# A change to a kernel

A Trainium2 kernel in raw Bass. Each change is traced through the code before it is run; then its result is given, and at the end why.

## The inputs

From the reference program:

~~~python
kernel_name = 'mk_early_fusion_embed_d4_tok_img256_r4_bb0d10'
~~~

The reference program's inputs, by name, type and shape:

~~~text
x: float32 [128, 1, 224, 224]
x_txt: int32 [128, 128]
L0_tok_W: float32 [7, 64]
L0_tok_b: float32 [64]
L0_txt_emb: float32 [12500, 64]
L0_attn_Wq: float32 [64, 64]
L0_attn_Wk: float32 [64, 64]
L0_attn_Wv: float32 [64, 64]
L0_ffn_gate_w: float32 [64, 16]
L0_ffn_gate_b: float32 [16]
L0_ffn_w1: float32 [16, 64, 128]
L0_ffn_b1: float32 [16, 128]
L0_ffn_w2: float32 [16, 128, 64]
L0_ffn_b2: float32 [16, 64]
L0_ffn_gamma: float32 [64]
L0_ffn_beta: float32 [64]
L1_attn_Wqkv: float32 [64, 192]
L1_attn_Wout: float32 [64, 64]
L1_attn_bout: float32 [64]
L1_attn_gamma: float32 [64]
L1_attn_beta: float32 [64]
L1_ffn_route_id: int32 [64]
L1_ffn_Wi: float32 [128, 64]
L1_ffn_bi: float32 [128]
L1_ffn_Wr: float32 [2, 16, 128, 128]
L1_ffn_br: float32 [2, 16, 128]
L1_ffn_Ws: float32 [2, 1, 128, 128]
L1_ffn_bs: float32 [2, 1, 128]
L1_ffn_Wo: float32 [64, 128]
L1_ffn_bo: float32 [64]
L2_attn_Wq: float32 [64, 64]
L2_attn_Wk: float32 [64, 64]
L2_attn_Wv: float32 [64, 64]
L2_ffn_router_w1: float32 [64, 32]
L2_ffn_router_b1: float32 [32]
L2_ffn_router_w2: float32 [32, 6]
L2_ffn_router_b2: float32 [6]
L2_ffn_expert_w1: float32 [6, 64, 64]
L2_ffn_expert_b1: float32 [6, 64]
L2_ffn_expert_w2: float32 [6, 64, 64]
L2_ffn_expert_b2: float32 [6, 64]
L2_ffn_expert_w3: float32 [6, 64, 64]
L2_ffn_expert_b3: float32 [6, 64]
L3_attn_Wq: float32 [64, 64]
L3_attn_bq: float32 [64]
L3_attn_Wk: float32 [64, 64]
L3_attn_bk: float32 [64]
L3_attn_Wv: float32 [64, 64]
L3_attn_bv: float32 [64]
L3_attn_Wo: float32 [64, 64]
L3_attn_bo: float32 [64]
L3_ffn_router_w: float32 [32, 64]
L3_ffn_router_b: float32 [32]
L3_ffn_W1: float32 [32, 64, 16]
L3_ffn_b1: float32 [32, 16]
L3_ffn_W2: float32 [32, 16, 64]
L3_ffn_b2: float32 [32, 64]
~~~

## The kernel

This version passes the check below. Parts that the changes do not touch are left out, as marked.

~~~python
from contextlib import ExitStack
import numpy as np
import concourse.bass as bass
from concourse import mybir
F32 = mybir.dt.float32
BF16 = mybir.dt.bfloat16
I32 = mybir.dt.int32
ALU = mybir.AluOpType
ACT = mybir.ActivationFunctionType
X = mybir.AxisListType.X
P = 128
BATCH, T, D = 128, 192, 64
IMG, TI, TT = 224, 64, 128
HALF = IMG // 2
VOCAB, TAPS = 12500, 5
QN = 2 * T
E0, F0 = 16, 128
E1, F1 = 16, 128
E2, R2 = 6, 32
E3, F3 = 32, 16
HEADS3 = 4
BIG = 1e30
# ... lines 23 to 29 stand in the diff
          ("a1_wq", P), ("a1_wk", P), ("a1_wv", P), ("a1_wo", 8 * P), ("a1_heads", P), ("a1_head", 8),
# ... lines 31 to 37 stand in the diff
          ("a3_wo", P), ("a3_bo", 1), ("a3_heads", 2 * HEADS3),
          ("f3_rw", 2 * D), ("f3_rb", 6 * E3), ("f3_rank", 6 * E3),
          ("f3_w1", 4 * P), ("f3_b1", 4), ("f3_shut", 4 * P), ("f3_w2", 4 * D), ("f3_b2", P)]
def columns(pack):
    at, where = 0, {}
    for name, n in pack:
        where[name] = (at, n)
        at += n
    return where, at
class Chip:
    def __init__(self, nc, quads, hidden, psum, eps):
        self.nc, self.quads, self.hidden, self.psum, self.eps = nc, quads, hidden, psum, eps
        self.operand = {}
        self.semaphores = []
    def semaphore(self, name):
# ... lines 53 to 61 left out
    def bank(self, u, i):
        return self.psum[:, 4 * u + i, :]
    def h_quad(self, q):
        return self.hidden[:, bass.ds(q * QN, QN)]
    def loop(self, eng, body):
        body(0)
        if self.quads > 2:
            with eng.Fori(1, self.quads // 2) as it:
                body(it)
def embedding(chip, images, neighbours):
    nc, op = chip.nc, chip.operand
    group, side = 16, 8
    with ExitStack() as ctx:
        def sb(n, shape, dt=F32):
            return ctx.enter_context(nc.sbuf_tensor(f"emb_{n}", shape, dt))
        def sem(n):
            return chip.semaphore(f"emb_{n}")
# ... lines 79 to 83 left out
        indexed, pool_passed = sem("indexed"), sem("pool_passed")
# ... lines 85 to 92 left out
        def loop(eng, body):
            body(0)
            if chip.quads > 8:
                with eng.Fori(1, chip.quads // 8) as it:
                    body(it)
        def pairs_of(k):
            return chip.hidden[:, bass.ds(k * 8 * T, 8 * T)].rearrange("p (g t) -> p g t", t=T)
        def load(eng, it, half):
            for u in range(2):
                k = 2 * it + u
                if not first(it):
                    eng.wait_ge(rows_done, k - 1)
                some = images[bass.ds(k * group + 8 * half, 8), :, :, :]
                eng.dma_start(image[:, 2 * u + half, :, :],
                              some.rearrange("i o (p a) c -> p (i o) (a c)", a=2)).then_inc(loaded[2 * u + half], 16)
# ... lines 108 to 111 left out
        def _(pool):
            def body(it):
                for u in range(2):
# ... lines 115 to 117 left out
                    pool.sem_inc(pool_passed, 1)
# ... lines 119 to 177 left out
        def _(act):
            def body(it):
                lanes = [(u, 2 * it + u) for u in range(2)]
                load(act, it, 1)
                for u, k in lanes:
                    act.wait_ge(rows_done, k + 1)
                    nc.scalar.activation(by_row[:, u, :, :], chip.psum[0:HALF, 4 * u:4 * u + 2, :],
                                         ACT.Copy).then_inc(by_row_ready, 1)
                for u, k in lanes:
                    act.wait_ge(cols_done, k + 1)
                    nc.scalar.activation(maps[:, u, :, :, :].rearrange("p i r c -> p (i r c)"), chip.bank(u, 2)[0:32, :],
                                         ACT.Copy).then_inc(maps_ready, 1)
                for u, k in lanes:
                    act.wait_ge(weighed, 2 * k + 1)
                    nc.scalar.activation(pairs_of(k)[:, 0:4, TI:T],
                                         chip.bank(u, 3).rearrange("p (g t) -> p g t", t=TT),
                                         ACT.Copy).then_inc(text_act, 1)
            loop(act, body)
        @block.vector
        def _(dve):
            def body(it):
                lanes = [(u, 2 * it + u) for u in range(2)]
                for u, k in lanes:
                    dve.wait_ge(embedded, k + 1)
                    nc.vector.tensor_scalar(pairs_of(k)[:, :, 0:TI].rearrange("p g (r c) -> p g c r", c=side),
                                            chip.bank(u, 0).rearrange("p (c g r) -> p g c r", c=side, g=8),
                                            op["tok_b"], None, ALU.add).then_inc(image_placed, 1)
# ... lines 205 to 209 left out
class Norm:
    def __init__(self, chip, ctx, tag, bank=None):
        nc = chip.nc
        self.chip, self.bank = chip, bank or chip.bank
        self.square = ctx.enter_context(nc.sbuf_tensor(f"{tag}_square", [P, 2, QN], F32))
        self.log = ctx.enter_context(nc.sbuf_tensor(f"{tag}_log", [P, 2, QN], F32))
        self.rstd = ctx.enter_context(nc.sbuf_tensor(f"{tag}_rstd", [P, 2, QN], F32))
        self.centred = chip.semaphore(f"{tag}_centred")
        self.squared = chip.semaphore(f"{tag}_squared")
        self.averaged = chip.semaphore(f"{tag}_averaged")
        self.logged = chip.semaphore(f"{tag}_logged")
        self.rstd_ready = chip.semaphore(f"{tag}_rstd_ready")
        self.ready = chip.semaphore(f"{tag}_ready")
    def centre(self, u, source):
        c = self.chip
        c.nc.tensor.matmul(self.bank(u, 0)[:, 0:QN], c.operand["centre"], source,
                           start=True, stop=True).then_inc(self.centred, 1)
    def squares(self, act, u, q):
        act.wait_ge(self.centred, q + 1)
        self.chip.nc.scalar.activation(self.square[:, u, :], self.bank(u, 0)[:, 0:QN],
                                       ACT.Square).then_inc(self.squared, 1)
    def average(self, pe, u, q):
        c = self.chip
        pe.wait_ge(self.squared, q + 1)
        c.nc.tensor.matmul(self.bank(u, 1)[:, 0:QN], c.operand["mean"], self.square[:, u, :],
                           start=True, stop=True).then_inc(self.averaged, 1)
    def logs(self, act, u, q):
        act.wait_ge(self.averaged, q + 1)
        self.chip.nc.scalar.activation(self.log[:, u, :], self.bank(u, 1)[:, 0:QN], ACT.Ln,
                                       bias=self.chip.eps[:, 0:1]).then_inc(self.logged, 1)
    def powers(self, act, u, q):
        act.wait_ge(self.logged, q + 1)
        self.chip.nc.scalar.activation(self.rstd[:, u, :], self.log[:, u, :], ACT.Exp,
                                       scale=-0.5).then_inc(self.rstd_ready, 1)
    def scale(self, dve, u, q, out):
        dve.wait_ge(self.rstd_ready, q + 1)
        self.chip.nc.vector.tensor_tensor(out, self.bank(u, 0)[:, 0:QN], self.rstd[:, u, :],
                                          ALU.mult).then_inc(self.ready, 1)
def attention(chip, name, score_scale, value_scale):
    nc, op, ident = chip.nc, chip.operand, chip.operand["ident"]
    with ExitStack() as ctx:
        def sb(n, shape, dt=F32):
# ... lines 252 to 447 stand in the diff
        return a.unsqueeze(2).to_broadcast([P, groups, experts])
    source = scores
    for n, (best, hot) in enumerate(((w["best1"], w["hot1"]), (w["best2"], w["hot2"]))):
        step(nc.vector.tensor_reduce(best[:, :], source, X, ALU.max))
        wait()
        step(nc.vector.tensor_tensor(w["equal"][:, :, :], source, wide(best[:, :]), ALU.is_equal))
        wait()
        step(nc.vector.tensor_tensor(w["ranked"][:, :, :], w["equal"][:, :, :], rank, ALU.mult))
        wait()
        step(nc.vector.tensor_reduce(w["first"][:, :], w["ranked"][:, :, :], X, ALU.max))
        wait()
# ... lines 459 to 464 left out
def gates_of_two(chip, dve, step, wait, experts, w, gap_ready, ratio_ready, gates_ready, it, groups=12):
# ... lines 466 to 480 left out
    nc.vector.tensor_tensor(w["gate"][:, :, :], w["gate1"][:, :, :], w["ranked"][:, :, :],
                            ALU.add).then_inc(gates_ready, 1)
    dve.wait_ge(gates_ready, it + 1)
def experts0(chip):
    nc, op = chip.nc, chip.operand
    with ExitStack() as ctx:
        def sb(n, shape, dt=F32):
            return ctx.enter_context(nc.sbuf_tensor(f"f0_{n}", shape, dt))
        def sem(n):
            return chip.semaphore(f"f0_{n}")
        rows = 3 * 2 * E0
        norm = Norm(chip, ctx, "f0_norm", lambda u, i: chip.psum[:, 6 + i, :])
        post = Norm(chip, ctx, "f0_post", lambda u, i: chip.psum[:, 6 + i, :])
        xn = sb("xn", [P, 2, QN])
# ... lines 495 to 501 left out
        parts = sb("parts", [P, 3, 3, 2 * E0], BF16)
# ... lines 503 to 509 left out
        set_up, scored = sem("set_up"), sem("scored")
# ... lines 511 to 522 left out
        yg_ready, h_ready = sem("yg_ready"), sem("h_ready")
        def at_start(q):
            return isinstance(q, int) and q == 0
        def loop(eng, quad):
            def both(it, last):
                for u in range(2):
                    quad(u, 2 * it + u, not (last and u == 1))
# ... lines 530 to 538 left out
        def _(pe):
            def score(u, q):
                pe.wait_ge(norm.ready, q + 1)
                for j in range(3):
                    last = nc.tensor.matmul(chip.psum[:, 7, 2 * E0 * j:2 * E0 * (j + 1)],
                                            xn[:, u, j * P:(j + 1) * P], op["f0_gate_w"], start=True, stop=True)
                last.then_inc(scored, 1)
# ... lines 546 to 552 left out
            def hidden(u, q, e):
# ... lines 554 to 557 left out
                for b in range(2):
                    half = slice(64 * b, 64 * b + 64)
# ... lines 560 to 585 left out
            def quad(u, q, more):
# ... lines 587 to 619 left out
        def _(act):
# ... lines 621 to 628 left out
            def quad(u, q, more):
# ... lines 630 to 670 left out
            nc.vector.tensor_copy(ident_b[:, :], op["ident"]).then_inc(set_up, 1)
# ... lines 672 to 701 left out
            def finish(u, q):
                yield post.scale(dve, u, q, yn[:, u, :])
                dve.wait_ge(post.ready, q + 1)
                yield nc.vector.tensor_scalar(yg[:, u, :], yn[:, u, :], op["f0_gamma"], op["f0_beta"],
                                              ALU.mult, ALU.add).then_inc(yg_ready, 1)
                dve.wait_ge(yg_ready, q + 1)
                yield nc.vector.tensor_tensor(chip.h_quad(q), chip.h_quad(q), yg[:, u, :], ALU.add)
# ... lines 709 to 739 left out
            def quad(u, q, more):
                pool.wait_ge(base_ready, q + 1)
                for e in range(E0):
                    if e:
                        pool.wait_ge(added, E0 * q + e)
                    pool.wait_ge(share_ready[e], q + 1)
                    nc.gpsimd.tensor_tensor(y[:, u, :], y[:, u, :], share[:, e % 2, :], ALU.add).then_inc(added, 1)
            loop(pool, quad)
def linear_attention(chip):
    nc, op, ident = chip.nc, chip.operand, chip.operand["ident"]
    with ExitStack() as ctx:
        def sb(n, shape, dt=F32):
            return ctx.enter_context(nc.sbuf_tensor(f"a1_{n}", shape, dt))
        def sem(n):
            return chip.semaphore(f"a1_{n}")
        norm = Norm(chip, ctx, "a1_norm")
        post = Norm(chip, ctx, "a1_post")
        xn = sb("xn", [P, 2, QN])
        value = sb("value", [P, 2, QN])
        query = sb("query", [P, 2, 3, P])
        peak = sb("peak", [P, 2, 2])
        total = sb("total", [P, 2, 2])
        inverse = sb("inverse", [P, 2, 2])
# ... lines 763 to 771 left out
        cleared = sem("cleared")
        projected, value_ready, query_ready = sem("projected"), sem("value_ready"), sem("query_ready")
        peak_ready, key_ready, inverse_ready = sem("peak_ready"), sem("key_ready"), sem("inverse_ready")
# ... lines 775 to 777 left out
        mixed, y_ready, yg_ready = sem("mixed"), sem("y_ready"), sem("yg_ready")
# ... lines 779 to 920 left out
def routed(chip):
    nc, op = chip.nc, chip.operand
    with ExitStack() as ctx:
        def sb(n, shape, dt=F32):
            return ctx.enter_context(nc.sbuf_tensor(f"f1_{n}", shape, dt))
        def sem(n):
            return chip.semaphore(f"f1_{n}")
        norm = Norm(chip, ctx, "f1_norm")
        xn = sb("xn", [P, 2, QN])
        shared = sb("shared", [P, 2, F1])
        weight = sb("weight", [P, 2, 2, 2, F1])
        bias = sb("bias", [P, 2, 2, 2])
# ... lines 933 to 939 left out
        left, h_ready = sem("left"), sem("h_ready")
# ... lines 941 to 1049 left out
        def sb(n, shape, dt=F32):
            return ctx.enter_context(nc.sbuf_tensor(f"f2_{n}", shape, dt))
        def sem(n):
            return chip.semaphore(f"f2_{n}")
# ... lines 1054 to 1057 left out
        norm = Norm(chip, ctx, "f2_norm", lambda u, i: chip.psum[:, 6 + i, :])
        xn = sb("xn", [P, 2, 2, QN])
# ... lines 1060 to 1063 left out
        top, total, inverse = (sb(n, [P, 12]) for n in ("top", "total", "inverse"))
# ... lines 1065 to 1067 left out
        parts = sb("parts", [P, 6, 3, 2 * E2], BF16)
# ... lines 1069 to 1077 left out
        set_up, routed_done, router_ready, scored = sem("set_up"), sem("routed_done"), sem("router_ready"), sem("scored")
# ... lines 1079 to 1084 left out
        summed, h_ready = sem("summed"), sem("h_ready")
# ... lines 1086 to 1089 left out
            def turn(it, last):
                for parity in range(2):
                    body(2 * it + parity, parity, not (last and parity == 1))
# ... lines 1093 to 1112 left out
            def score(v, q):
                pe.wait_ge(router_ready, q + 1)
                for j in range(3):
                    at = 2 * E2 * (3 * v + j)
                    last = nc.tensor.matmul(chip.psum[:, 6, at:at + 2 * E2], router[:, v, j * P:(j + 1) * P],
                                            op["f2_rw2"][0:2 * R2, :], start=True, stop=True)
                last.then_inc(scored, 1)
# ... lines 1120 to 1271 left out
            nc.vector.tensor_copy(ident_b[:, :], op["ident"]).then_inc(set_up, 1)
# ... lines 1273 to 1369 left out
def heads_attention(chip):
    nc, op, ident = chip.nc, chip.operand, chip.operand["ident"]
    hd = D // HEADS3
    wide = HEADS3 * (P + hd) + 64
    with ExitStack() as ctx:
        def sb(n, shape, dt=F32):
            return ctx.enter_context(nc.sbuf_tensor(f"a3_{n}", shape, dt))
        def sem(n):
            return chip.semaphore(f"a3_{n}")
        square, centred, log, rstd = sb("square", [P, QN]), sb("centred", [P, QN]), sb("log", [P, QN]), sb("rstd", [P, QN])
        xn = sb("xn", [P, 2, QN])
# ... lines 1381 to 1383 left out
        value = sb("value", [P, 2, 2, wide])
        value_z = sb("value_z", [P, 2, 2, wide])
        peak = sb("peak", [P, 2, 3, 2])
        total = sb("total", [P, 2, 3, 2])
        inverse = sb("inverse", [P, 2, 3, 2])
        prob = sb("prob", [P, 2, 3, 2, T])
        even = sb("even", [P, 2, 3, 2, T])
        prob_t = sb("prob_t", [P, 2, 3, QN])
        mix_b = sb("mix_b", [P, QN], BF16)
        mix = sb("mix", [P, QN])
        cleared, pool_passed = sem("cleared"), sem("pool_passed")
        centre_done, centre_kept, average_done, log_ready, rstd_ready, xn_ready = (sem(n) for n in (
            "centre_done", "centre_kept", "average_done", "log_ready", "rstd_ready", "xn_ready"))
        query_done, query_ready, query_b_ready = sem("query_done"), sem("query_ready"), sem("query_b_ready")
        key_done, key_ready, value_done, value_ready = sem("key_done"), sem("key_ready"), sem("value_done"), sem("value_ready")
        heads = range(HEADS3)
        scored, peak_ready, exp_ready, inverse_ready, even_act, even_dve, prob_done, prob_act, prob_dve, mixed = (
            [sem(f"{n}{h}") for h in heads] for n in (
                "scored", "peak_ready", "exp_ready", "inverse_ready", "even_act", "even_dve", "prob_done",
                "prob_act", "prob_dve", "mixed"))
        mix_b_ready, mix_ready, left, h_ready = sem("mix_b_ready"), sem("mix_ready"), sem("left"), sem("h_ready")
        spare = chip.psum[:, 7, 0:QN]
        def scores_of(h):
            at = 3 * (h % 2)
            return chip.psum[:, at:at + 3, 0:QN].rearrange("p c (g t) -> p c g t", t=T)
# ... lines 1409 to 1418 left out
            def both(it, last):
                for u in range(2):
                    quad(u, 2 * it + u, not (last and u == 1), not last)
# ... lines 1422 to 1431 left out
            def centre(q):
                nc.tensor.matmul(spare, op["centre"], chip.h_quad(q), start=True, stop=True).then_inc(centre_done, 1)
            def average(q):
                pe.wait_ge(centre_kept, 2 * q + 2)
                nc.tensor.matmul(spare, op["mean"], square[:, :], start=True, stop=True).then_inc(average_done, 1)
# ... lines 1437 to 1442 left out
            def values(u, q):
                pe.wait_ge(key_ready, q + 1)
                for s in range(3):
                    last = nc.tensor.matmul(spare[:, s * P:(s + 1) * P], xn[:, u, s * P:(s + 1) * P],
                                            op["a3_wv"], start=True, stop=True)
                last.then_inc(value_done, 1)
# ... lines 1449 to 1545 left out
            def deviation(q):
                act.wait_ge(average_done, q + 1)
                nc.scalar.activation(log[:, :], spare, ACT.Ln, bias=chip.eps[:, 0:1]).then_inc(log_ready, 1)
                act.wait_ge(log_ready, q + 1)
                nc.scalar.activation(rstd[:, :], log[:, :], ACT.Exp, scale=-0.5).then_inc(rstd_ready, 1)
# ... lines 1551 to 1598 left out
            def normed(u, q):
                dve.wait_ge(rstd_ready, q + 1)
                nc.vector.tensor_tensor(xn[:, u, :], centred[:, :], rstd[:, :], ALU.mult).then_inc(xn_ready, 1)
# ... lines 1602 to 1624 left out
            def keep_turned(step):
                if step is None:
                    return
                u, q, h = step
                dve.wait_ge(prob_done[h], q + 1)
                before = earlier(u, q, h, 2)
                if before:
                    dve.wait_ge(mixed[before[2]], before[1] + 1)
                nc.vector.tensor_copy(prob_t[:, h % 2, 1, :], turned_of(h, 1)).then_inc(prob_dve[h], 1)
# ... lines 1634 to 1636 left out
            def finish(q):
                dve.wait_ge(left, q + 1)
                nc.vector.scalar_tensor_tensor(chip.h_quad(q), spare, op["a3_bo"],
                                               chip.h_quad(q), ALU.add, ALU.add).then_inc(h_ready, 1)
# ... lines 1641 to 1689 left out
            def quad(u, q, more, more2):
                if more:
                    spread_queries(1 - u, q + 1)
            spread_queries(0, 0)
            loop(pool, quad)
def experts3(chip):
    nc, op, ident = chip.nc, chip.operand, chip.operand["ident"]
    groups = E3 * F3 // P
    with ExitStack() as ctx:
        def sb(n, shape, dt=F32):
            return ctx.enter_context(nc.sbuf_tensor(f"f3_{n}", shape, dt))
        def sem(n):
            return chip.semaphore(f"f3_{n}")
        norm = Norm(chip, ctx, "f3_norm")
        xn = sb("xn", [P, 2, QN])
# ... lines 1705 to 1716 left out
        scored, hot_ready, hot_done = sem("scored"), sem("hot_ready"), sem("hot_done")
# ... lines 1718 to 1725 left out
        def _(pe):
            pe.wait_ge(set_up, 3)
            def body(it):
# ... lines 1729 to 1750 left out
                def hidden(g):
                    for u, q in lanes:
# ... lines 1753 to 1755 left out
                        for b in range(2):
                            half = slice(64 * b, 64 * b + 64)
# ... lines 1758 to 1787 left out
        def _(act):
            nc.scalar.preload_act_table_set("natural_log_exp_and_others")
            def body(it):
# ... lines 1791 to 1801 left out
                for g in range(groups):
                    for u, q in lanes:
# ... lines 1804 to 1806 left out
                        nc.scalar.activation(hid[:, u, g % 2, 0, :], chip.bank(u, 0)[:, 0:QN], ACT.Relu,
                                             bias=op["f3_b1"][:, g:g + 1]).then_inc(hid_act[g], 1)
# ... lines 1809 to 1816 left out
        def _(dve):
# ... lines 1818 to 1823 left out
            def body(it):
# ... lines 1825 to 1845 left out
                for g in range(groups):
                    for u, q in lanes:
# ... lines 1848 to 1850 left out
                        nc.vector.tensor_scalar(hid[:, u, g % 2, 1, :], chip.bank(u, 1)[:, 0:QN],
                                                op["f3_b1"][:, g:g + 1], 0.0, ALU.add, ALU.max).then_inc(hid_dve[g], 1)
                for u, q in lanes:
                    dve.wait_ge(used[groups - 1], q + 1)
                    nc.vector.scalar_tensor_tensor(final[:, u, :], chip.bank(u, 3)[:, 0:QN], 0.0, chip.h_quad(q),
                                                   ALU.max, ALU.add).then_inc(final_ready, 1)
# ... lines 1857 to 1871 left out
def build(nc, images, tokens, neighbours, embed, pack_a, pack_b, pack_c, routes, out, quads=BATCH // 4):
    with ExitStack() as ctx:
        def sb(n, shape, dt=F32):
            return ctx.enter_context(nc.sbuf_tensor(f"{n}_sbuf", shape, dt))
        hidden = sb("hidden", [P, 2 * quads * T])
        eps = sb("eps", [P, 1])
        weights_b = sb("weights_b", [P, columns(PACK_B)[1]])
        psum = ctx.enter_context(nc.psum_tensor("psum", [P, 8, 512], F32))
        chip = Chip(nc, quads, hidden, psum, eps)
        chip.place(PACK_B, weights_b)
        chip.routes = sb("routes", [1, E1 * 4], I32)
        chip.out = out
        loaded = ctx.enter_context(nc.semaphore("loaded"))
# ... lines 1885 to 1923 left out
        chip.end_phase()
        experts3(chip)
        chip.end_phase()
def twice(a):
    out = np.zeros((P,) + a.shape[1:], np.float32)
    out[:a.shape[0]] = a
    out[64:64 + a.shape[0]] = a
    return out
def diagonal(a, rows=64, cols=None):
    cols = a.shape[1] if cols is None else cols
    out = np.zeros((P, 2 * cols), np.float32)
# ... lines 1935 to 1946 stand in the diff
    def haar(n, sign):
        m = np.zeros((n // 2, n))
        m[np.arange(n // 2), 2 * np.arange(n // 2)] = 0.7071067811865476
        m[np.arange(n // 2), 2 * np.arange(n // 2) + 1] = sign * 0.7071067811865476
        return m
    def resize(n):
        step = n / 8
        at = (np.arange(8)[:, None] + 0.5) * step - 0.5
        w = np.maximum(0, 1 - np.abs(at - np.arange(n)[None, :]) / step)
        return w / w.sum(axis=1, keepdims=True)
    low = haar(IMG, 1)
# ... lines 1958 to 1968 left out
def pack_operands(**w):
    w = {k: np.asarray(v) for k, v in w.items()}
    f = filters().reshape(32, IMG)
    eye = np.eye(P)
    parts = {
        "rows": f.reshape(32, HALF, 2).transpose(1, 2, 0).reshape(HALF, 64),
        "cols": f.reshape(32, 2, HALF).transpose(2, 1, 0).reshape(HALF, 64),
        "tok_b": twice(w["L0_tok_b"][:, None]),
        "taps": np.concatenate([eye * t for t in (0.1, 0.2, 0.4, 0.2, 0.1)], axis=1),
        "ident": eye,
        "centre": diagonal(np.eye(D) - 1 / D),
        "mean": diagonal(np.full((D, D), 1 / D)),
    }
# ... lines 1982 to 1988 stand in the diff
        "f0_w1": twice(w["L0_ffn_w1"].transpose(1, 0, 2).reshape(D, -1)),
        "f0_b1": w["L0_ffn_b1"].T,
        "f0_w2": w["L0_ffn_w2"].transpose(1, 0, 2).reshape(F0, -1),
        "f0_b2": np.tile(diagonal(w["L0_ffn_b2"], rows=E0)[0:2 * E0], (3, 1)),
        "f0_pick": np.tile(np.eye(2 * E0).reshape(2 * E0, 2, E0).transpose(0, 2, 1).reshape(2 * E0, -1), (3, 1)),
        "f0_gamma": twice(w["L0_ffn_gamma"][:, None]), "f0_beta": twice(w["L0_ffn_beta"][:, None]),
        "a1_wq": diagonal(w["L1_attn_Wqkv"][:, 0:64]), "a1_wk": diagonal(w["L1_attn_Wqkv"][:, 64:128]),
        "a1_wv": diagonal(w["L1_attn_Wqkv"][:, 128:192]),
        "a1_wo": np.stack([diagonal(np.tile(w["L1_attn_Wout"][8 * jr:8 * jr + 8], (8, 1))) for jr in range(8)], axis=1),
        "a1_heads": np.kron(np.eye(16), np.ones((8, 8))),
        "a1_head": np.kron(np.ones((2, 1)), np.kron(np.eye(8), np.ones((8, 1)))),
# ... lines 2000 to 2013 left out
        "f2_b3": np.tile(diagonal(w["L2_ffn_expert_b3"], rows=E2)[0:2 * E2], (3, 1)),
        "f2_pick": np.tile(np.eye(2 * E2).reshape(2 * E2, 2, 3, 2).transpose(0, 2, 1, 3).reshape(2 * E2, -1), (3, 1)),
# ... lines 2016 to 2030 left out
    for e in range(E2):
        half = slice(64 * (e % 2), 64 * (e % 2) + 64)
# ... lines 2033 to 2060 left out
~~~

## The check

Each version is built for the chip and then run in the instruction-level simulator with its race detector on. The run must end, and the outputs must be finite and agree with the reference within bounds. A version can fail by a data race, a semaphore race, a deadlock, NaN or inf, wrong values, a read of memory that it has not written, or a refusal by the build. The simulator fills memory that was never written with NaN and refuses most reads of bytes that still belong to an earlier tile.

## Change 1, to the kernel above

~~~diff
--- before.py
+++ after.py
@@ -23,7 +23,7 @@
 EPS = 1e-5
 PACK_A = [("rows", 64), ("cols", 64), ("tok_b", 1), ("taps", TAPS * P)]
 PACK_B = [("ident", P), ("centre", P), ("mean", P),
-          ("a0_wk", P), ("a0_wq", P), ("a0_wv", 4 * P),
+          ("a0_wk", P), ("a0_wq", P), ("a0_wv", P),
           ("f0_gate_w", 2 * E0), ("f0_gate_b", 6 * E0), ("f0_rank", 6 * E0),
           ("f0_w1", E0 * F0), ("f0_b1", E0), ("f0_w2", E0 * D), ("f0_b2", P), ("f0_pick", 2 * E0),
           ("f0_gamma", 1), ("f0_beta", 1),
@@ -31,7 +31,7 @@
           ("a1_bo", 1), ("a1_gamma", 1), ("a1_beta", 1)]
 PACK_C = [("f1_wi", F1), ("f1_bi", 1), ("f1_wr", 2 * E1 * F1), ("f1_br", 2 * E1),
           ("f1_ws", 2 * F1), ("f1_bs", 2), ("f1_wo", D), ("f1_bo", 1),
-          ("a2_wk", P), ("a2_wq", P), ("a2_wv", 4 * P),
+          ("a2_wk", P), ("a2_wq", P), ("a2_wv", P),
           ("f2_rw1", 2 * R2), ("f2_rb1", 1), ("f2_rw2", 2 * E2), ("f2_rb2", 12 * E2), ("f2_rank", 6 * E2),
           ("f2_w1", 3 * P), ("f2_b1", 3), ("f2_w2", 3 * P), ("f2_b2", 3), ("f2_w3", 3 * D), ("f2_b3", P), ("f2_pick", 2 * E2),
           ("a3_wq", P), ("a3_bq", 1), ("a3_wk", P), ("a3_bk", 1), ("a3_wv", P), ("a3_bv", P),
@@ -252,196 +252,243 @@
             return ctx.enter_context(nc.sbuf_tensor(f"{name}_{n}", shape, dt))
         def sem(n):
             return chip.semaphore(f"{name}_{n}")
-        norm = Norm(chip, ctx, f"{name}_norm")
         m_t = sb("m_t", [P, P])
+        square, centred, log, rstd = sb("square", [P, QN]), sb("centred", [P, QN]), sb("log", [P, QN]), sb("rstd", [P, QN])
         xn = sb("xn", [P, 2, QN])
         xb = sb("xb", [P, 2, 6, 2, 64])
         ym = sb("ym", [P, 2, QN])
-        xt = sb("xt", [P, 2, 2, P])
-        xz = sb("xz", [P, 2, 2, P])
-        peak = sb("peak", [P, 2, 6])
-        total = sb("total", [P, 2, 6])
-        inverse = sb("inverse", [P, 2, 6])
+        value = sb("value", [P, 2, 2, P])
+        value_z = sb("value_z", [P, 2, 2, P])
+        peak = sb("peak", [P, 2, 3, 2])
+        total = sb("total", [P, 2, 3, 2])
+        inverse = sb("inverse", [P, 2, 3, 2])
         prob = sb("prob", [P, 2, 3, 2, T])
+        even = sb("even", [P, 2, 3, 2, T])
         prob_t = sb("prob_t", [P, 2, 3, QN])
-        mix = sb("mix", [P, 2, 3, 2, 64])
-        mix_t = sb("mix_t", [P, 2, 2, 3, 64])
-        m_done, m_ready = sem("m_done"), sem("m_ready")
-        cleared, pool_passed = sem("cleared"), sem("pool_passed")
-        xb_ready, ym_done, ym_ready = sem("xb_ready"), sem("ym_done"), sem("ym_ready")
-        xt_done, xt_ready, xz_ready = sem("xt_done"), sem("xt_ready"), sem("xz_ready")
-        scored, peak_ready, exp_ready = sem("scored"), sem("peak_ready"), sem("exp_ready")
-        inverse_ready = sem("inverse_ready")
-        prob_done, prob_act, prob_dve = sem("prob_done"), sem("prob_act"), sem("prob_dve")
-        mixed, mix_ready, mix_done, mix_t_ready = sem("mixed"), sem("mix_ready"), sem("mix_done"), sem("mix_t_ready")
-        valued, h_ready = sem("valued"), sem("h_ready")
-        def scores_of(u, pair):
-            two = chip.psum[:, 4 * u + 2 * pair:4 * u + 2 * pair + 2, :]
-            return two.rearrange("p b (c n) -> p (b c) n", n=256)[:, 0:3, 0:T]
+        m_done, m_ready, cleared, pool_passed = sem("m_done"), sem("m_ready"), sem("cleared"), sem("pool_passed")
+        centre_done, square_ready, centred_ready, average_done, log_ready, rstd_ready, xn_ready = (sem(n) for n in (
+            "centre_done", "square_ready", "centred_ready", "average_done", "log_ready", "rstd_ready", "xn_ready"))
+        xb_ready, ym_done, ym_ready, value_done, value_ready = (sem(n) for n in (
+            "xb_ready", "ym_done", "ym_ready", "value_done", "value_ready"))
+        scored, peak_ready, exp_ready, inverse_ready, even_act, even_dve = (sem(n) for n in (
+            "scored", "peak_ready", "exp_ready", "inverse_ready", "even_act", "even_dve"))
+        prob_done, prob_act, prob_dve, mixed, h_ready = (sem(n) for n in (
+            "prob_done", "prob_act", "prob_dve", "mixed", "h_ready"))
+        spare = chip.psum[:, 7, 0:QN]
+        def scores_of(u):
+            return chip.psum[:, 3 * u:3 * u + 3, 0:QN].rearrange("p c (g t) -> p c g t", t=T)
+        def below(q, n):
+            return isinstance(q, int) and q < n
+        def loop(eng, quad):
+            turns = chip.quads // 2
+            def both(it, last):
+                for u in range(2):
+                    quad(u, 2 * it + u, not (last and u == 1), not last)
+            both(0, turns == 1)
+            if turns > 2:
+                with eng.Fori(1, turns - 1) as it:
+                    both(it, False)
+            if turns > 1:
+                both(turns - 1, True)
         block = ctx.enter_context(nc.Block())
         @block.tensor
         def _(pe):
-            nc.tensor.matmul(chip.bank(0, 3)[:, 0:P], op[f"{name}_wk"], op[f"{name}_wq"],
-                             start=True, stop=True).then_inc(m_done, 1)
+            def centre(q):
+                if not below(q, 1):
+                    pe.wait_ge(ym_ready, q)
+                nc.tensor.matmul(spare, op["centre"], chip.h_quad(q), start=True, stop=True).then_inc(centre_done, 1)
+            def average(q):
+                pe.wait_ge(square_ready, q + 1)
+                nc.tensor.matmul(spare, op["mean"], square[:, :], start=True, stop=True).then_inc(average_done, 1)
+            def multiply_m(u, q):
+                pe.wait_ge(xn_ready, q + 1)
+                nc.tensor.matmul(spare, m_t[:, :], xn[:, u, :], start=True, stop=True).then_inc(ym_done, 1)
+            def score(u, q):
+                pe.wait_ge(xb_ready, q + 1)
+                pe.wait_ge(ym_ready, q + 1)
+                if not below(q, 2):
+                    pe.wait_ge(prob_act, 2 * q - 2)
+                    pe.wait_ge(prob_dve, q - 1)
+                for c in range(3):
+                    for pair in range(2):
+                        last = nc.tensor.matmul(scores_of(u)[:, c, pair, :],
+                                                xb[:, u, 3 * pair + c, :, :].rearrange("p b t -> p (b t)"),
+                                                ym[:, u, pair * T:(pair + 1) * T], start=True, stop=True)
+                last.then_inc(scored, 1)
+            def turn(u, q):
+                pe.wait_ge(even_dve, q + 1)
+                pe.wait_ge(even_act, q + 1)
+                for s in range(3):
+                    for c in range(3):
+                        probs = even[:, u, c, :, :].rearrange("p g t -> p (g t)")[:, s * P:(s + 1) * P]
+                        last = nc.tensor.transpose(chip.psum[:, 3 * u + s, c * P:(c + 1) * P], probs, ident)
+                last.then_inc(prob_done, 1)
+            def mixing(u, q):
+                pe.wait_ge(prob_act, 2 * q + 2)
+                pe.wait_ge(prob_dve, q + 1)
+                if below(q, chip.quads - 1) or not isinstance(q, int):
+                    pe.wait_ge(value_ready, q + 2)
+                for pair in range(2):
+                    for middle in (False, True):
+                        for b in range(2):
+                            v = (value_z if middle else value)[:, u, pair, b * D:(b + 1) * D]
+                            probs = prob_t[:, u, 1 if middle else 2 * pair, :].rearrange(
+                                "p (c b t) -> p b c t", c=3, b=2)[:, b, :, :]
+                            last = nc.tensor.matmul(
+                                chip.psum[64 * b:64 * b + 64, 6, pair * T:(pair + 1) * T]
+                                .rearrange("p (c t) -> p c t", c=3), v, probs,
+                                start=(pair == 0 and not middle), stop=middle, skip_group_check=True)
+                last.then_inc(mixed, 1)
+            def values(u, q):
+                if not below(q, 2):
+                    pe.wait_ge(h_ready, q - 1)
+                elif q == 1:
+                    pe.wait_ge(value_ready, 1)
+                for s in range(3):
+                    last = nc.tensor.matmul(chip.psum[:, 6, s * P:(s + 1) * P], xn[:, u, s * P:(s + 1) * P],
+                                            op[f"{name}_wv"], start=True, stop=True)
+                last.then_inc(value_done, 1)
+            def quad(u, q, more, more2):
+                score(u, q)
+                if more:
+                    multiply_m(1 - u, q + 1)
+                if not below(q, 2):
+                    mixing(u, q - 2)
+                if more2:
+                    centre(q + 2)
+                if not below(q, 1):
+                    turn(1 - u, q - 1)
+                values(u, q)
+                if more2:
+                    average(q + 2)
+            nc.tensor.matmul(spare[:, 0:P], op[f"{name}_wk"], op[f"{name}_wq"], start=True, stop=True).then_inc(m_done, 1)
             pe.wait_ge(m_ready, 1)
-            pe.wait_ge(cleared, 2)
-            def body(it):
-                lanes = [(u, 2 * it + u) for u in range(2)]
-                for u, q in lanes:
-                    if not (isinstance(it, int) and it == 0):
-                        pe.wait_ge(h_ready, q - 1)
-                    norm.centre(u, chip.h_quad(q))
-                for u, q in lanes:
-                    norm.average(pe, u, q)
-                for u, q in lanes:
-                    pe.wait_ge(norm.ready, q + 1)
-                    nc.tensor.matmul(chip.bank(u, 1)[:, 0:QN], m_t[:, :], xn[:, u, :],
-                                     start=True, stop=True).then_inc(ym_done, 1)
-                    for s, out in ((0, chip.bank(u, 2)[:, 0:P]), (2, chip.bank(u, 2)[:, P:2 * P]),
-                                   (1, chip.bank(u, 3)[:, 0:P])):
-                        last = nc.tensor.transpose(out, xn[:, u, s * P:(s + 1) * P], ident)
-                    last.then_inc(xt_done, 1)
-                for u, q in lanes:
-                    pe.wait_ge(xb_ready, q + 1)
-                    pe.wait_ge(ym_ready, q + 1)
-                    pe.wait_ge(xt_ready, q + 1)
-                    pe.wait_ge(xz_ready, q + 1)
-                    for pair in range(2):
-                        for c in range(3):
-                            last = nc.tensor.matmul(scores_of(u, pair)[:, c, :],
-                                                    xb[:, u, 3 * pair + c, :, :].rearrange("p b t -> p (b t)"),
-                                                    ym[:, u, pair * T:(pair + 1) * T], start=True, stop=True)
-                        last.then_inc(scored, 1)
-                for u, q in lanes:
-                    pe.wait_ge(exp_ready, 2 * q + 2)
-                    for s in range(3):
-                        for c in range(3):
-                            keys = prob[:, u, c, :, :].rearrange("p g t -> p (g t)")[:, s * P:(s + 1) * P]
-                            last = nc.tensor.transpose(chip.bank(u, s)[:, c * P:(c + 1) * P], keys, ident)
-                        last.then_inc(prob_done, 1)
-                for u, q in lanes:
-                    pe.wait_ge(prob_act, 2 * q + 2)
-                    pe.wait_ge(prob_dve, q + 1)
-                    for pair in range(2):
-                        for c in range(3):
-                            out = chip.bank(u, 3 if pair else 0)[:, c * P:(c + 1) * P]
-                            nc.tensor.matmul(out, prob_t[:, u, 2 * pair, c * P:(c + 1) * P], xt[:, u, pair, :],
-                                             start=True, stop=False)
-                            last = nc.tensor.matmul(out, prob_t[:, u, 1, c * P:(c + 1) * P], xz[:, u, pair, :],
-                                                    start=False, stop=True)
-                    last.then_inc(mixed, 1)
-                for u, q in lanes:
-                    pe.wait_ge(mix_ready, q + 1)
-                    for c in range(3):
-                        last = nc.tensor.transpose(chip.bank(u, 1)[:, c * P:(c + 1) * P],
-                                                   mix[:, u, c, :, :].rearrange("p g d -> p (g d)"), ident)
-                    last.then_inc(mix_done, 1)
-                for u, q in lanes:
-                    pe.wait_ge(mix_t_ready, q + 1)
-                    for pair in range(2):
-                        for b in range(2):
-                            wv = op[f"{name}_wv"][:, (2 * pair + b) * P:(2 * pair + b + 1) * P]
-                            last = nc.tensor.matmul(chip.bank(u, 2)[:, pair * T:(pair + 1) * T], wv,
-                                                    mix_t[:, u, b, :, :].rearrange("p c t -> p (c t)"),
-                                                    start=(b == 0), stop=(b == 1))
-                    last.then_inc(valued, 1)
-            chip.loop(pe, body)
+            centre(0)
+            average(0)
+            multiply_m(0, 0)
+            centre(1)
+            average(1)
+            loop(pe, quad)
+            turn(1, chip.quads - 1)
+            pe.wait_ge(value_ready, chip.quads)
+            mixing(0, chip.quads - 2)
+            pe.wait_ge(h_ready, chip.quads - 1)
+            mixing(1, chip.quads - 1)
         @block.scalar
         def _(act):
             nc.scalar.preload_act_table_set("natural_log_exp_and_others")
+            def squares(q):
+                act.wait_ge(centred_ready, q + 1)
+                nc.scalar.activation(square[:, :], centred[:, :], ACT.Square).then_inc(square_ready, 1)
+            def deviation(q):
+                act.wait_ge(average_done, q + 1)
+                nc.scalar.activation(log[:, :], spare, ACT.Ln, bias=chip.eps[:, 0:1]).then_inc(log_ready, 1)
+                act.wait_ge(log_ready, q + 1)
+                nc.scalar.activation(rstd[:, :], log[:, :], ACT.Exp, scale=-0.5).then_inc(rstd_ready, 1)
+            def keep_ym(u, q):
+                act.wait_ge(ym_done, q + 1)
+                nc.scalar.activation(ym[:, u, :], spare, ACT.Copy).then_inc(ym_ready, 1)
+            def keep_turned(u, q):
+                act.wait_ge(prob_done, q + 1)
+                for s in (0, 2):
+                    nc.scalar.activation(prob_t[:, u, s, :], chip.psum[:, 3 * u + s, 0:QN], ACT.Copy).then_inc(prob_act, 1)
+            def quad(u, q, more, more2):
+                if more:
+                    deviation(q + 1)
+                    keep_ym(1 - u, q + 1)
+                act.wait_ge(peak_ready, q + 1)
+                for c in range(3):
+                    for pair in range(2):
+                        last = nc.scalar.activation(prob[:, u, c, pair, :], scores_of(u)[:, c, pair, :], ACT.Exp,
+                                                    bias=peak[:, u, c, pair:pair + 1],
+                                                    accum_out=total[:, u, c, pair:pair + 1])
+                last.then_inc(exp_ready, 1)
+                if more2:
+                    squares(q + 2)
+                if not below(q, 1):
+                    keep_turned(1 - u, q - 1)
+                act.wait_ge(inverse_ready, q + 1)
+                for pair in range(2):
+                    last = nc.scalar.activation(even[:, u, 2, pair, :], prob[:, u, 2, pair, :], ACT.Copy,
+                                                scale=inverse[:, u, 2, pair:pair + 1])
+                last.then_inc(even_act, 1)
             act.wait_ge(m_done, 1)
-            nc.scalar.activation(m_t[:, :], chip.bank(0, 3)[:, 0:P], ACT.Copy,
-                                 scale=score_scale).then_inc(m_ready, 1)
-            def body(it):
-                lanes = [(u, 2 * it + u) for u in range(2)]
-                for u, q in lanes:
-                    norm.squares(act, u, q)
-                for u, q in lanes:
-                    norm.logs(act, u, q)
-                for u, q in lanes:
-                    norm.powers(act, u, q)
-                for u, q in lanes:
-                    act.wait_ge(ym_done, q + 1)
-                    nc.scalar.activation(ym[:, u, :], chip.bank(u, 1)[:, 0:QN], ACT.Copy).then_inc(ym_ready, 1)
-                    act.wait_ge(xt_done, q + 1)
-                    nc.scalar.activation(xt[:, u, :, :], chip.bank(u, 2)[:, 0:2 * P].rearrange("p (g d) -> p g d", g=2),
-                                         ACT.Copy).then_inc(xt_ready, 1)
-                for u, q in lanes:
-                    for pair in range(2):
-                        act.wait_ge(peak_ready, 2 * q + pair + 1)
-                        for c in range(3):
-                            last = nc.scalar.activation(prob[:, u, c, pair, :], scores_of(u, pair)[:, c, :], ACT.Exp,
-                                                        bias=peak[:, u, 3 * pair + c:3 * pair + c + 1],
-                                                        accum_out=total[:, u, 3 * pair + c:3 * pair + c + 1])
-                        last.then_inc(exp_ready, 1)
-                for u, q in lanes:
-                    for s in (0, 2):
-                        act.wait_ge(prob_done, 3 * q + s + 1)
-                        nc.scalar.activation(prob_t[:, u, s, :], chip.bank(u, s)[:, 0:QN],
-                                             ACT.Copy).then_inc(prob_act, 1)
-                for u, q in lanes:
-                    act.wait_ge(mix_done, q + 1)
-                    nc.scalar.activation(mix_t[:, u, :, :, :].rearrange("p b c t -> p c b t"),
-                                         chip.bank(u, 1)[:, 0:QN].rearrange("p (c b t) -> p c b t", c=3, b=2),
-                                         ACT.Copy).then_inc(mix_t_ready, 1)
-            chip.loop(act, body)
+            nc.scalar.activation(m_t[:, :], spare[:, 0:P], ACT.Copy, scale=score_scale).then_inc(m_ready, 1)
+            squares(0)
+            deviation(0)
+            keep_ym(0, 0)
+            squares(1)
+            loop(act, quad)
+            keep_turned(1, chip.quads - 1)
         @block.vector
         def _(dve):
-            def body(it):
-                lanes = [(u, 2 * it + u) for u in range(2)]
-                for u, q in lanes:
-                    norm.scale(dve, u, q, xn[:, u, :])
-                for u, q in lanes:
-                    dve.wait_ge(xt_done, q + 1)
+            def keep_centred(q):
+                dve.wait_ge(centre_done, q + 1)
+                nc.vector.tensor_copy(centred[:, :], spare).then_inc(centred_ready, 1)
+            def normed(u, q):
+                dve.wait_ge(rstd_ready, q + 1)
+                dve.wait_ge(centred_ready, q + 1)
+                nc.vector.tensor_tensor(xn[:, u, :], centred[:, :], rstd[:, :], ALU.mult).then_inc(xn_ready, 1)
+            def keep_turned(u, q):
+                dve.wait_ge(prob_done, q + 1)
+                nc.vector.tensor_copy(prob_t[:, u, 1, :], chip.psum[:, 3 * u + 1, 0:QN]).then_inc(prob_dve, 1)
+            def finish(q):
+                dve.wait_ge(mixed, q + 1)
+                nc.vector.scalar_tensor_tensor(chip.h_quad(q), chip.psum[:, 6, 0:QN], value_scale,
+                                               chip.h_quad(q), ALU.mult, ALU.add).then_inc(h_ready, 1)
+            def keep_values(u, q):
+                dve.wait_ge(value_done, q + 1)
+                slices = chip.psum[:, 6, 0:QN].rearrange("p (s d) -> p s d", d=P)
+                nc.vector.tensor_copy(value[:, u, :, :], slices[:, 0:3:2, :])
+                for pair in range(2):
+                    half = slice(64 * pair, 64 * pair + 64)
+                    last = nc.vector.tensor_copy(value_z[half, u, pair, :], slices[half, 1, :])
+                last.then_inc(value_ready, 1)
+            def quad(u, q, more, more2):
+                if more:
+                    normed(1 - u, q + 1)
+                dve.wait_ge(scored, q + 1)
+                nc.vector.tensor_reduce(peak[:, u, :, :], scores_of(u), X, ALU.max, negate=True).then_inc(peak_ready, 1)
+                if not below(q, 2):
+                    finish(q - 2)
+                if more2:
+                    keep_centred(q + 2)
+                if not below(q, 1):
+                    keep_turned(1 - u, q - 1)
+                dve.wait_ge(exp_ready, q + 1)
+                nc.vector.reciprocal(inverse[:, u, :, :], total[:, u, :, :]).then_inc(inverse_ready, 1)
+                keep_values(u, q)
+                dve.wait_ge(inverse_ready, q + 1)
+                for c in range(2):
                     for pair in range(2):
-                        half = slice(64 * pair, 64 * pair + 64)
-                        last = nc.vector.tensor_copy(xz[half, u, pair, :], chip.bank(u, 3)[half, 0:P])
-                    last.then_inc(xz_ready, 1)
-                for u, q in lanes:
-                    for pair in range(2):
-                        dve.wait_ge(scored, 2 * q + pair + 1)
-                        nc.vector.tensor_reduce(peak[:, u, 3 * pair:3 * pair + 3], scores_of(u, pair), X, ALU.max,
-                                                negate=True).then_inc(peak_ready, 1)
-                for u, q in lanes:
-                    dve.wait_ge(exp_ready, 2 * q + 2)
-                    nc.vector.reciprocal(inverse[:, u, :], total[:, u, :]).then_inc(inverse_ready, 1)
-                for u, q in lanes:
-                    dve.wait_ge(prob_done, 3 * q + 2)
-                    nc.vector.tensor_copy(prob_t[:, u, 1, :], chip.bank(u, 1)[:, 0:QN]).then_inc(prob_dve, 1)
-                for u, q in lanes:
-                    dve.wait_ge(mixed, q + 1)
-                    dve.wait_ge(inverse_ready, q + 1)
-                    for b in range(2):
-                        half = slice(64 * b, 64 * b + 64)
-                        for pair in range(2):
-                            out = chip.bank(u, 3 if pair else 0)[half, 0:QN].rearrange("p (c b d) -> p c b d", c=3, b=2)
-                            last = nc.vector.tensor_tensor(
-                                mix[half, u, :, pair, :], out[:, :, b, :],
-                                inverse[half, u, 3 * pair:3 * pair + 3].unsqueeze(2).to_broadcast([64, 3, 64]), ALU.mult)
-                    last.then_inc(mix_ready, 1)
-                for u, q in lanes:
-                    dve.wait_ge(valued, q + 1)
-                    nc.vector.scalar_tensor_tensor(chip.h_quad(q), chip.bank(u, 2)[:, 0:QN], value_scale,
-                                                   chip.h_quad(q), ALU.mult, ALU.add).then_inc(h_ready, 1)
-            chip.loop(dve, body)
+                        last = nc.vector.tensor_scalar(even[:, u, c, pair, :], prob[:, u, c, pair, :],
+                                                       inverse[:, u, c, pair:pair + 1], None, ALU.mult)
+                last.then_inc(even_dve, 1)
+            keep_centred(0)
+            normed(0, 0)
+            keep_centred(1)
+            dve.wait_ge(cleared, 2)
+            loop(dve, quad)
+            keep_turned(1, chip.quads - 1)
+            finish(chip.quads - 2)
+            finish(chip.quads - 1)
         @block.gpsimd
         def _(pool):
+            nc.gpsimd.memset(value_z[:, :, :, :], 0.0).then_inc(cleared, 1)
             nc.gpsimd.memset(xb[:, :, :, :, :], 0.0).then_inc(cleared, 1)
-            nc.gpsimd.memset(xz[:, :, :, :], 0.0).then_inc(cleared, 1)
-            def body(it):
-                lanes = [(u, 2 * it + u) for u in range(2)]
-                for u, q in lanes:
-                    pool.wait_ge(norm.ready, q + 1)
-                    if not (isinstance(it, int) and it == 0):
-                        pool.wait_ge(scored, 2 * q - 2)
-                    pool.wait_ge(cleared, 2)
-                    pool.sem_inc(pool_passed, 1)
-                    for b in range(2):
-                        half = slice(64 * b, 64 * b + 64)
-                        last = nc.gpsimd.tensor_copy(xb[half, u, :, b, :],
-                                                     xn[half, u, :].rearrange("p (c t) -> p c t", t=64))
-                    last.then_inc(xb_ready, 1)
-            chip.loop(pool, body)
+            pool.wait_ge(cleared, 2)
+            def spread_queries(u, q):
+                pool.wait_ge(xn_ready, q + 1)
+                if not below(q, 2):
+                    pool.wait_ge(scored, q - 1)
+                pool.sem_inc(pool_passed, 1)
+                for b in range(2):
+                    half = slice(64 * b, 64 * b + 64)
+                    last = nc.gpsimd.tensor_copy(xb[half, u, :, b, :],
+                                                 xn[half, u, :].rearrange("p (c t) -> p c t", t=64))
+                last.then_inc(xb_ready, 1)
+            spread_queries(0, 0)
+            loop(pool, lambda u, q, more, more2: spread_queries(1 - u, q + 1) if more else None)
 def top_two(chip, dve, step, wait, scores, rank, experts, w, groups=12):
     nc = chip.nc
     def wide(a):
@@ -1935,12 +1982,6 @@
     for b in range(2):
         out[b * rows:b * rows + a.shape[0], b * cols:b * cols + a.shape[1]] = a
     return out
-def placed(a):
-    out = np.zeros((P, 4, P), np.float32)
-    for g in range(2):
-        for b in range(2):
-            out[64 * g:64 * g + 64, 2 * g + b, 64 * b:64 * b + 64] = a
-    return out.reshape(P, 4 * P)
 def spread(a, n=6):
     return np.tile(np.asarray(a).reshape(1, -1), (P, n))
 def filters():
@@ -1982,7 +2023,7 @@
     for n, layer in (("a0", "L0"), ("a2", "L2")):
         parts[f"{n}_wk"] = diagonal(w[f"{layer}_attn_Wk"])
         parts[f"{n}_wq"] = diagonal(w[f"{layer}_attn_Wq"])
-        parts[f"{n}_wv"] = placed(w[f"{layer}_attn_Wv"].T)
+        parts[f"{n}_wv"] = diagonal(w[f"{layer}_attn_Wv"].T)
     parts |= {
         "f0_gate_w": diagonal(w["L0_ffn_gate_w"]), "f0_gate_b": spread(w["L0_ffn_gate_b"]),
         "f0_rank": spread(np.arange(E0, 0, -1)),
~~~

### Trace

1. Hunks in order.
- PACK_B, PACK_C: `a0_wv` and `a2_wv` shrink from `4 * P` to `P` columns.
- `attention` is rewritten as a skewed pipeline. New buffers: single-slot `square`, `centred`, `log`, `rstd`; two-slot `value`, `value_z`, `even`. PSUM: banks `3u..3u+2` hold scores and transposes, bank 6 values and mixing, bank 7 `spare`. New semaphores and a new `loop`.
- `placed` is removed; `wv` becomes `diagonal(Wv.T)`, 128 × 128.

2. Loop. With `quads = 32`, `turns = 16`: `both(0)` gives q = 0, 1, `Fori(1, 15)` gives 2..29, `both(15, True)` gives 30, 31. `more` is false at 31 only, `more2` at 30 and 31. Each per-quad semaphore ends at 32, `prob_act` at 64.

3. Bank 7, prologue. The PE order is the M matmul, `wait_ge(m_ready, 1)`, `centre(0)`, `average(0)`, `multiply_m(0, 0)`, `centre(1)`, `average(1)`.
- `centre(0)` follows ACT's copy through `m_ready`.
- `average(0)` waits `square_ready`, which follows `centred_ready`, the completion of DVE's read of `spare`.
- `multiply_m` waits `xn_ready`, behind `rstd_ready`, behind `log_ready`, so the Ln read is done.
- `centre(1)` waits `ym_ready >= 1`, the completion of `keep_ym(0, 0)`.

4. Bank 7, steady state. In quad q the writes are `multiply_m(q+1)`, `centre(q+2)`, `average(q+2)`. `multiply_m(q+1)` waits `xn_ready >= q+2`, behind `deviation(q+1)`. `centre(q+2)` waits `ym_ready >= q+2`, raised by `keep_ym(q+1)`. `average` is gated as in step 3. No two engines hold the bank together.

5. Single-slot buffers.
- Does `keep_centred(q+2)` overwrite `centred` under `normed(q+1)` or `squares(q+1)`? It waits `centre_done`, behind `ym_ready >= q+2`, behind `multiply_m(q+1)`, which waited `xn_ready >= q+2`. `squares(q+1)` completed before `average(q+1)`.
- `square`: `squares(q+2)` is behind the same chain, later than `average_done` of q+1.
- `log`, `rstd`: `deviation(q+1)` waits `average_done >= q+2`; PE passed `xn_ready >= q+1` earlier in its stream, so `normed(q)` and the Exp of q are finished.

6. Score banks. `score(q)` waits `prob_act >= 2q-2` and `prob_dve >= q-1`; at q = 2 these are 2 and 1, the three copies of quad 0. `peak` reads after `scored`, the Exp after `peak_ready`, so DVE and ACT do not overlap. `turn(q)` waits `even_dve` and `even_act`, both behind `inverse_ready` and `exp_ready`. In `keep_turned` ACT reads banks 3u and 3u+2 and DVE reads 3u+1; `prob_done` now comes once, after all nine transposes.

7. Bank 6. The order is `mixing(q-2)`, `finish(q-2)`, `values(q)`, `keep_values(q)`, `mixing(q-1)`.
- `values(q)` waits `h_ready >= q-1`, that is `finish(q-2)`; q = 1 waits `value_ready >= 1`; q = 0 is first.
- `mixing(m)` waits `value_ready >= m+2`, the copy out of `values(m+1)`. For m = 0..29 this comes from the loop; for m = 30 it is 32, which is reached. For m = 31 `below(31, 31)` is false, and `wait_ge(h_ready, 31)` covers `finish(30)`.
- `keep_values` increments on its last copy only. The Trainium skill, "PSUM — Partial Sum Buffer", gives the VectorE and ScalarE queues as strict FIFO; the older code's last-only increments rest on the same ground, and completion order for VectorE is not stated there.

8. Accumulation flags in `mixing`. `start=(pair == 0 and not middle)` is set on two matmuls: b = 0 on partitions 0–63, b = 1 on 64–127. The same page states that a start clears the bits of the whole bank on the written quadrants only, so b = 1 does not disturb b = 0. Pair 0 middle adds on columns 0–191, where bits are set. Pair 1 first writes columns 192–383, where bits are clear, and overwrites the old values; its middle adds. All four use rows 0–127, so they differ in column tile only. Whether the check accepts the group with `skip_group_check=True` is not stated in the Trainium skill.

9. Two-slot buffers.
- `value[u]`: `keep_values(q)` follows `value_done >= q+1`, behind `h_ready >= q-1`, behind `mixed` of q-2, the last reader.
- `value_z`: the Pool memset is ordered before DVE by `dve.wait_ge(cleared, 2)`; PE reads after `value_ready`.
- `xn[1-u]`: `normed(q+1)` overwrites quad q-1. Readers are `values(q-1)`, `multiply_m(q-1)` and the Pool copy. DVE waited `value_done >= q` in `keep_values(q-1)` and `scored >= q`, behind `xb_ready >= q`. For q+1 = 1 the slot is fresh.
- `xb`: `spread_queries(q)` waits `scored >= q-1`.
- `ym[1-u]`: `ym_done` of q+1 is issued after `score(q)`; the Trainium skill, "TensorE: Matmul & The Clock Gate", states that matmuls end in program order, so `score(q-1)` is done.
- `prob_t[u]`: `keep_turned(q-1)` in quad q overwrites q-3, whose `mixing` ran in PE quad q-1, before `turn(q-1)`.
- `even[u]`: written after `inverse_ready` of q, behind `scored` of q, which follows `turn(q-2)` on PE.
- `prob`, `peak`, `total`, `inverse` of q: `scored >= q+1` lies behind `prob_act >= 2q-2`, behind `turn(q-2)`, which waited both `even_*` of q-2. All readers of q-2 have finished.
- `h_quad(q)`: read by `centre(q)` four quads before `finish(q)`.

10. Deadlock, quad 0 and a middle quad. ACT: `deviation(q+1)` needs `average(q+1)`, end of PE quad q-1; `keep_ym(q+1)` needs `multiply_m(q+1)`, after `score(q)`, which needs `keep_turned(q-2)` from quad q-1 on both engines. DVE: `normed(q+1)`, peak, `finish(q-2)`, `keep_centred(q+2)`, `keep_turned(q-1)` follow the PE order score, mixing, centre, turn. The reciprocal needs Exp(q), which ACT reaches without later DVE work. `keep_values(q)` needs `values(q)`, which needs `finish(q-2)`, already issued. ACT's `inverse_ready` wait comes after its `keep_turned(q-1)`, needing only `turn(q-1)`. `average(q+2)` needs `squares(q+2)`, issued before that. In the tail `turn(1, 31)`, both `keep_turned`, `mixing` and `finish` alternate without a cycle.

11. Values. Scores keep the same operands. Probabilities are normalised before the transpose, c = 0, 1 on DVE and c = 2 on ACT. Bank s then holds keys `s*P..` of (pair, t) on partitions and (c, b, t) on columns, matching `"p (c b t) -> p b c t"`. `values` gives xnᵀ · diagonal(Wv.T): keys on partitions, (b, d) on columns. The old path used Wv.T as `lhsT` over d, the same contraction. `slices[:, 0:3:2, :]` puts s = 0 in pair 0, s = 2 in pair 1; `value_z` keeps partitions 0–63 for pair 0, 64–127 for pair 1. Output partitions `64b + d` and columns `pair*T + 64c + t` match `h_quad`.

12. Legality and space. `finish` has one PSUM input; `normed` has two SBUF inputs from partition 0. GpSimd touches SBUF only. `even` adds 9,216 bytes, while `mix`, `mix_t`, half the norm buffers and pack columns go. The semaphore count is similar. Packing and `place` lines are left out.

13. Weighing. No unordered access, unmet wait or layout error was found. The riskiest access is `mixing` into bank 6, closed by `pe.wait_ge(value_ready, q + 2)` and the per-half start; the remaining doubt is the group check. The version is expected to pass.

Verdict before the run: it passes the check (chance of passing: 82 in 100).

### Result

The version passed the check.

## Why change 1 passed

A near version failed with a data race:

~~~text
PsumBankConflict: PSUM bank conflict (core 0): Activation READ(psum) and the earlier DVE READ(psum) both use PSUM bank 7, partitions 0-31, and nothing orders them: the earlier instruction is DVE instruction #18 and engine Activation is only synchronized with DVE instructions through #17.
Prior Instruction I-1887 : DVE TensorCopy wait:S[a0_centre_done]>=1 out=[dt.float32@a0_centred_set:[[384, 128], [1, 384]]] in=[dt.float32@psum_set+3584:[[4096, 128], [1, 384]]]  update:S[a0_centred_ready]++1
[cut]
~~~

From that version to this one:

~~~diff
--- before.py
+++ after.py
@@ -300,5 +300,4 @@
             def average(q):
                 pe.wait_ge(square_ready, q + 1)
-                pe.wait_ge(centred_ready, q + 1)
                 nc.tensor.matmul(spare, op["mean"], square[:, :], start=True, stop=True).then_inc(average_done, 1)
             def multiply_m(u, q):
@@ -380,6 +379,6 @@
             nc.scalar.preload_act_table_set("natural_log_exp_and_others")
             def squares(q):
-                act.wait_ge(centre_done, q + 1)
-                nc.scalar.activation(square[:, :], spare, ACT.Square).then_inc(square_ready, 1)
+                act.wait_ge(centred_ready, q + 1)
+                nc.scalar.activation(square[:, :], centred[:, :], ACT.Square).then_inc(square_ready, 1)
             def deviation(q):
                 act.wait_ge(average_done, q + 1)
~~~

The tightest place is PSUM bank 7, `spare`, which PE writes three times per quad and both DVE and ACT read. The Trainium skill, "PSUM — Partial Sum Buffer", states that two engines on one bank × quadrant at once raise a collision error, read against read included; the message applies the same rule.

In the near version `squares` waited on `centre_done` and read `spare`, while `keep_centred` waited on the same count and copied `spare` in `nc.vector.tensor_copy(centred[:, :], spare)`. The message names that copy, I-1887, with wait `a0_centre_done` >= 1 and update `a0_centred_ready`. The ACT read is cut from the message, but the diff fixes it: the read of `spare` in `squares` is the only ACT read that differs between the two versions, and `squares(0)` is released by the same `centre_done` >= 1. The wait `pe.wait_ge(centred_ready, q + 1)` in `average` ordered PE behind DVE, not `squares` behind DVE.

The passing version has `act.wait_ge(centred_ready, q + 1)` and squares `centred[:, :]` from SBUF, so DVE alone reads the centred values out of bank 7. The removed PE wait is implied: `square_ready` follows `centred_ready`, so `average` cannot overwrite `spare` under the copy. ACT's remaining reads of the bank wait on `m_done`, `average_done` and `ym_done`, and the next `centre` waits on `m_ready` or `ym_ready`. On a chip this version is not run.

The trace in hindsight. Steps 3 and 4 decided it: step 3 traced `average(0)` through `square_ready` to `centred_ready`, the chain that the near version lacked on ACT. Step 9 has two false details. "four quads before `finish(q)`": this holds for q = 2 to 29; `finish(30)` and `finish(31)` run in the tail after the loop; `centre(0)` and `centre(1)` run in the prologue, and their finishes come in quads 2 and 3. The label `prob_t[u]` names the wrong slot: in quad q, `keep_turned(1 - u, q - 1)` writes slot `1 - u`; the ordering given there holds. Step 8's "All four" miscounts: `mixing` issues eight matmuls, two pairs by two values of `middle` by two halves. Step 12 rested on left-out packing and `place` lines, and its "half the norm buffers" omits the new `centred`: six slots of `QN` columns become four. The result settles step 8's doubt: the check accepts the group with `skip_group_check=True`. Step 7's doubt on last-only VectorE increments is settled for the checker, not for the chip.

To carry over. When a change moves several stages onto one shared PSUM bank, list every ACT and DVE read of that bank: an ACT and a DVE reader of one quadrant, released by the same PE semaphore, conflict unless one is ordered after the other's completion or reads an SBUF copy.
